# A change to a kernel

A Trainium2 kernel in raw Bass. Each change is traced through the code before it is run; then its result is given, and at the end why.

## The inputs

From the reference program:

~~~python
kernel_name = 'mk_prb_d1_jaxref_r4_c3cc49'
_drawn_inputs = setup_inputs
def setup_inputs(seed: int=0):
    np.random.seed(seed)
    _w = jnp.asarray
    def _L0_attn_setup():
        import jax, jax.numpy as jnp
        import numpy as np
        N_HEAD = 16
        N_EMBED = 512
        N_BLOCK = 512
        THETA = 10000.0
        def _rope_cos_sin(n_head, head_dim):
            freqs = THETA ** (-(jnp.arange(0, head_dim, 2, dtype=jnp.float32) / head_dim))
            t = jnp.arange(n_head, dtype=jnp.float32)
            ang = jnp.outer(t, freqs)
            return (jnp.cos(ang)[None, :, None, :], jnp.sin(ang)[None, :, None, :])
        def _apply_rope(x, cos, sin):
            B, H, T, hd = x.shape
            xp = x.reshape(B, H, T, hd // 2, 2)
            a, b = (xp[..., 0], xp[..., 1])
            out = jnp.stack([a * cos - b * sin, a * sin + b * cos], axis=-1)
            return out.reshape(B, H, T, hd)
        key = jax.random.key(seed)
        ks = jax.random.split(key, 5)
        E = N_EMBED
        x = jax.random.normal(ks[0], (2, 512, E), dtype=jnp.float32)
        s = 1.0 / np.sqrt(E)
        w_attn = jax.random.normal(ks[1], (E, 3 * E), dtype=jnp.float32) * s
        b_attn = jnp.zeros((3 * E,), dtype=jnp.float32)
        w_proj = jax.random.normal(ks[2], (E, E), dtype=jnp.float32) * s
        b_proj = jnp.zeros((E,), dtype=jnp.float32)
        return {'x': x, 'w_attn': w_attn, 'b_attn': b_attn, 'w_proj': w_proj, 'b_proj': b_proj}
    _L0_attn_in = _L0_attn_setup()
    def _L0_ffn_setup():
        import jax, jax.numpy as jnp
        import numpy as np
        TOP_K = 2
        key = jax.random.key(seed)
        k1, k2, k3, k4 = jax.random.split(key, 4)
        B, S, H, I, E = (2, 256, 512, 352, 8)
        hidden_states = jax.random.normal(k1, (B, S, H), dtype=jnp.float32)
        gate_w = jax.random.normal(k2, (E, H), dtype=jnp.float32) * (1.0 / np.sqrt(H))
        w1 = jax.random.normal(k3, (E, 2 * I, H), dtype=jnp.float32) * (1.0 / np.sqrt(H))
        w2 = jax.random.normal(k4, (E, H, I), dtype=jnp.float32) * (1.0 / np.sqrt(I))
        return {'hidden_states': hidden_states, 'gate_w': gate_w, 'w1': w1, 'w2': w2}
    _L0_ffn_in = _L0_ffn_setup()
    _d = {'L0_attn_x': _L0_attn_in['x'], 'L0_attn_w_attn': _L0_attn_in['w_attn'], 'L0_attn_b_attn': _L0_attn_in['b_attn'], 'L0_attn_w_proj': _L0_attn_in['w_proj'], 'L0_attn_b_proj': _L0_attn_in['b_proj'], 'L0_ffn_gate_w': _L0_ffn_in['gate_w'], 'L0_ffn_w1': _L0_ffn_in['w1'], 'L0_ffn_w2': _L0_ffn_in['w2']}
    _x0 = _d['L0_attn_x']
    _d['L0_attn_x'] = jax.random.normal(jax.random.fold_in(jax.random.key(seed), 1), (2, 1024, 512), dtype=_x0.dtype)
    del _x0
    return _d
def setup_inputs(seed=0):
    import zlib
    import numpy as np
    out = dict(_drawn_inputs(seed))
    spreads = {'L0_attn_b_attn': (0.0, 0.8), 'L0_attn_b_proj': (0.0, 0.1)}
    factors = {}
    for name, (base, spread) in spreads.items():
        noise = np.random.default_rng([zlib.crc32(name.encode()), seed]).standard_normal(out[name].shape)
        drawn = base * np.exp(spread * noise) if base else spread * noise
        out[name] = jnp.asarray(drawn.astype(out[name].dtype))
    for name, factor in factors.items():
        out[name] = (out[name] * factor).astype(out[name].dtype)
    return out
~~~

## The kernel

This version passes the check below. Parts that the changes do not touch are left out, as marked.

~~~python
import concourse.bass as bass
from concourse import mybir
from contextlib import ExitStack
F32 = mybir.dt.float32
F32R = mybir.dt.float32r
BF16 = mybir.dt.bfloat16
U32 = mybir.dt.uint32
I32 = mybir.dt.int32
ALU = mybir.AluOpType
ACT = mybir.ActivationFunctionType
AX = mybir.AxisListType
P = 128
B, S, D = 2, 1024, 512
T = B * S
H, HD = 16, 32
DK = D // P
CH = 512
NCH = T // CH
TPC = CH // P
NT = T // P
E, I, TOPK = 8, 352, 2
HG = P // HD
NG = H // HG
QK_TILES = 2 * NG
# ... lines 25 to 29 left out
def as_f32(ap):
    return ap.bitcast(F32)
class Memory:
    def __init__(self, nc, ctx):
        self.nc, self.ctx = nc, ctx
    def sbuf(self, name, shape, dtype):
        return self.ctx.enter_context(self.nc.sbuf_tensor(name, shape, dtype))
    def psum(self, name, shape, dtype=F32):
        return self.ctx.enter_context(self.nc.psum_tensor(name, shape, dtype))
    def sem(self, name):
        return self.ctx.enter_context(self.nc.semaphore(name))
def project_qkv(nc, keep, scratch, x, w_attn, bias_qk, bias_qk_pair, bias_v, gate_t, rope_cos, rope_sin,
                rope_cos_col, rope_sin_col):
    ctx = ExitStack()
    with ctx:
# ... lines 45 to 50 left out
        turned = m.sbuf("turned", [P, DK, D], F32)
# ... lines 52 to 73 left out
        xn = m.sbuf("xn", [P, TPC, D], F32)
        ident, logits = m.sbuf("ident", [P, P], F32), keep["logits"]
        RING = 6
        banks = [m.psum(f"bank{i}", [P, CH]) for i in range(RING)]
        USES = DK + 1 + TPC + QK_TILES + 1
# ... lines 79 to 93 left out
        pool_chain = m.sem("pool_chain")
# ... lines 95 to 116 left out
        def _(sp):
# ... lines 118 to 124 left out
            with sp.Fori(0, NCH) as c:
                sp.wait_ge(xn_done, (c + 1) * TPC)
                sp.dma_start(xn_view[bass.ds(c, 1)].rearrange("c p a d -> (c p) a d"), xn[:]).then_inc(xn_stored, 16)
                for a in range(TPC):
                    sp.wait_ge(v_ready, c * TPC + (a + 1))
                    sp.dma_start(v_view[:, bass.ds(c * TPC + a, 1), :], st_v[:, a:a + 1, :]).then_inc(v_free[a], 16)
                for i in range(QK_TILES):
                    sp.wait_ge(st_ready, c * QK_TILES + (i + 1))
                    sp.dma_start(qk_hi_view[i, :, bass.ds(c * CH, CH)], as_f32(st_hi[:, i % STG, :])).then_inc(st_free[i % STG], 16)
                    sp.dma_start(qk_lo_view[i, :, bass.ds(c * CH, CH)], as_f32(st_lo[:, i % STG, :])).then_inc(st_free[i % STG], 16)
# ... lines 135 to 141 left out
        def _(pool):
            nc.gpsimd.memset(ident[:], 0.0).then_inc(pool_chain, 1)
            pool.wait_ge(pool_chain, 1)
# ... lines 145 to 150 left out
            for i, (lo, hi) in enumerate(parts[1:]):
                w = w_raw[:, :, lo:hi]
                pair = w.rearrange("p k (n two) -> p k n two", two=2)
# ... lines 154 to 159 left out
                last.then_inc(pool_chain, 1)
                done += 1
                pool.wait_ge(pool_chain, done)
                for k in range(DK):
                    last = nc.gpsimd.tensor_tensor(w[:, k, :], w[:, k, :], cos_row[:], ALU.mult)
                last.then_inc(pool_chain, 1)
                done += 1
                pool.wait_ge(pool_chain, done)
                nc.gpsimd.tensor_tensor(w, w, turned[:], ALU.add).then_inc(pool_chain, 1)
                done += 1
                pool.wait_ge(pool_chain, done)
                nc.gpsimd.tensor_copy(w_hi[:, :, lo:hi], w).then_inc(pool_chain, 1)
                done += 1
                pool.wait_ge(pool_chain, done)
                nc.gpsimd.tensor_tensor(w_lo[:, :, lo:hi], w, as_f32(w_hi[:, :, lo:hi]), ALU.subtract).then_inc(wqk_done, 1)
            for c in range(1, NCH):
                pool.wait_ge(rstd_done, 2)
                pool.wait_ge(bank_full, (c - 1) * USES + DK)
                pool.wait_ge(xn_stored, c * 16)
                for a in range(TPC):
                    t = c * TPC + a
                    nc.gpsimd.tensor_scalar(xn[:, a, :], x_raw[:, t, :], mean_var[:, t, 0:1], rstd[:, t:t + 1],
                                            ALU.subtract, ALU.mult).then_inc(xn_done, 1)
        @block.scalar
        def _(act):
# ... lines 185 to 192 left out
            for i in (1, 0, 2):
                lo, hi = parts[i]
                act.dma_start(w_raw[:, :, lo:hi], w_view[:, :, lo:hi]).then_inc(w_in[i], 16)
# ... lines 196 to 199 left out
            nc.scalar.copy(gate_hi[:], gate_raw[:]).then_inc(whi_done, 1)
# ... lines 201 to 210 left out
            nc.scalar.copy(w_hi[:, :, 2 * D:3 * D], w_raw[:, :, 2 * D:3 * D]).then_inc(whi_done, 1)
            act.wait_ge(bias_done, 1)
            with act.Fori(0, NCH) as c:
                for k in range(DK):
                    act.wait_ge(bank_full, c * USES + (k + 1))
                    nc.scalar.copy(xt_hi[:, k, :], banks[k % RING][:]).then_inc(hi_done, 1)
                for i in range(QK_TILES):
                    u = U_QK + i
                    act.wait_ge(bank_full, c * USES + (u + 1))
# ... lines 220 to 223 left out
        def _(dve):
            n = [0]
            def link(ins):
                n[0] += 1
                ins.then_inc(chain, 1)
                dve.wait_ge(chain, n[0])
            def invert(lo, hi, number):
                r, v, t = rstd[:, lo:hi], mean_var[:, lo:hi, 1], newton[:, lo:hi]
                dve.wait_ge(root_done, number)
# ... lines 233 to 237 left out
                dve.wait_ge(rstd_done, number)
# ... lines 239 to 255 left out
            nc.vector.tensor_tensor(gate_lo[:], gate_raw[:], as_f32(gate_hi[:]), ALU.subtract).then_inc(wlo_done, 1)
            dve.wait_ge(whi_done, 2)
            nc.vector.tensor_tensor(w_lo[:, :, 2 * D:3 * D], w_raw[:, :, 2 * D:3 * D], as_f32(w_hi[:, :, 2 * D:3 * D]),
                                    ALU.subtract).then_inc(wlo_done, 1)
# ... lines 260 to 264 left out
            with dve.Fori(0, NCH) as c:
                HI = DK + QK_TILES
                for k in range(DK):
                    dve.wait_ge(hi_done, c * HI + (k + 1))
                    nc.vector.tensor_tensor(xt_lo[:, k, :], banks[k % RING][:], as_f32(xt_hi[:, k, :]),
                                            ALU.subtract).then_inc(bank_free, 1)
                u = U_GATE
                dve.wait_ge(bank_full, c * USES + (u + 1))
                nc.vector.tensor_copy(logits_t[0:E, :], banks[u % RING][0:E, :]).then_inc(bank_free, 1)
                for a in range(TPC):
                    u = U_V + a
                    dve.wait_ge(bank_full, c * USES + (u + 1))
                    dve.wait_ge(v_free[a], (c + 1) * 16)
                    nc.vector.tensor_tensor(st_v[:, a, :], banks[u % RING][:], bias_v_row[:], ALU.add).then_inc(v_ready, 1)
                for i in range(QK_TILES):
                    u = U_QK + i
                    dve.wait_ge(hi_done, c * HI + (DK + i + 1))
                    nc.vector.scalar_tensor_tensor(st_lo[:, i % STG, :], banks[u % RING][:], bias_rot[:, i:i + 1],
                                                   as_f32(st_hi[:, i % STG, :]), ALU.add, ALU.subtract).then_inc(st_ready, 1)
                u = U_LT
                dve.wait_ge(bank_full, c * USES + (u + 1))
                nc.vector.tensor_copy(logits[:, bass.ds(c * TPC, TPC), :],
                                      banks[u % RING][:].rearrange("p (a q) -> p a q", q=P)[:, :, 0:E]).then_inc(bank_free, 1)
        @block.tensor
        def _(pe):
# ... lines 290 to 292 left out
            def claim(c, u):
                if u >= RING:
                    sem, per, number = reads[u - RING]
                    pe.wait_ge(sem, c * per + number + (sem is bank_free))
                else:
                    pe.wait_ge(bank_free, c * (DK + 2) + 1)
# ... lines 299 to 306 left out
            with pe.Fori(0, NCH) as c:
# ... lines 308 to 324 left out
                for i in range(QK_TILES):
                    u = U_QK + i
                    if i % NG == 0:
                        pe.wait_ge(wqk_done, i // NG + 1)
# ... lines 329 to 338 left out
def route(nc, keep, scratch):
    ctx = ExitStack()
    with ctx:
# ... lines 342 to 346 left out
        before = m.sbuf("before", [P, P], BF16)
# ... lines 348 to 364 left out
        place = m.sbuf("place", [P, NT, E], F32)
# ... lines 366 to 371 left out
        consts, pool_chain = m.sem("consts_r"), m.sem("pool_chain_r")
        chain, shift_done, exp_done = m.sem("chain_r"), m.sem("shift_done_r"), m.sem("exp_done_r")
# ... lines 374 to 376 left out
        def _(pool):
            nc.gpsimd.iota(iota_e[:], pattern=[[1, E]], base=0, channel_multiplier=0,
                           allow_small_or_imprecise_dtypes=True).then_inc(consts, 1)
            nc.gpsimd.iota(iota_rows[:], pattern=[[P, NT]], base=0, channel_multiplier=0,
                           allow_small_or_imprecise_dtypes=True).then_inc(consts, 1)
            nc.gpsimd.iota(iota_tile[:], pattern=[[1, SLOT_TILES]], base=0, channel_multiplier=0,
                           allow_small_or_imprecise_dtypes=True).then_inc(consts, 1)
            pool.wait_ge(consts, 3)
            nc.gpsimd.memset(ones[:], 1.0).then_inc(consts, 1)
            nc.gpsimd.memset(before[:], 0.0).then_inc(pool_chain, 1)
            pool.wait_ge(pool_chain, 1)
            nc.gpsimd.affine_select(out=before[:], in_=before[:], compare_op=ALU.is_ge, fill=1.0, base=0,
                                    pattern=[[-1, P]], channel_multiplier=1).then_inc(consts, 1)
        @block.scalar
        def _(act):
            act.wait_ge(shift_done, 1)
            nc.scalar.activation(expd[:], shifted[:], ACT.Exp).then_inc(exp_done, 1)
        @block.tensor
        def _(pe):
            pe.wait_ge(consts, 5)
            pe.wait_ge(both_done, 1)
            rows = both[:].rearrange("p a e -> p (a e)")
            nc.tensor.matmul(rank_ps[:, 0:NT * E], before[:], rows, start=True, stop=True).then_inc(counted, 1)
            nc.tensor.matmul(total_ps[:, 0:NT * E], ones[:], rows, start=True, stop=True).then_inc(counted, 1)
        @block.vector
        def _(dve):
            n = [0]
            def link(ins):
                n[0] += 1
                ins.then_inc(chain, 1)
# ... lines 407 to 411 left out
            V.tensor_tensor(shifted[:], logits[:], per_tile(top1[:]), ALU.subtract).then_inc(shift_done, 1)
            dve.wait_ge(exp_done, 1)
# ... lines 414 to 423 left out
            dve.wait_ge(consts, 5)
# ... lines 425 to 452 left out
            V.tensor_copy(keep["slot"][:], slot_f[:])
# ... lines 454 to 458 left out
def experts(nc, keep, scratch, x, w_proj, b_proj, w1_t, w2_t):
    ctx = ExitStack()
    with ctx:
# ... lines 462 to 467 left out
        ident = m.sbuf("ident3", [P, P], F32)
        RES = 4
        res = m.sbuf("res", [P, RES, D], F32)
        rows = m.sbuf("rows", [P, 2, D], F32)
# ... lines 472 to 478 left out
        down = [m.psum(f"down{r}", [P, CH]) for r in range(2)]
        ident_done, pool_chain = m.sem("ident3_done"), m.sem("pool_chain3")
# ... lines 481 to 484 left out
        biased, proj_full, res_done = m.sem("biased"), m.sem("proj_full"), m.sem("res_done")
        rows_in = [m.sem(f"rows_in{r}") for r in range(2)]
        y_out = [m.sem(f"y_out{r}") for r in range(2)]
        turned, turned_read = m.sem("rows_turned"), m.sem("rows_t_done")
# ... lines 489 to 491 left out
        x_rows = x.rearrange("b (a p) d -> (b a) p d", p=P)
        res_rows = scratch["res"].rearrange("(a p) d -> a p d", p=P)
        in_rows = scratch["routed"].rearrange("(a p) d -> a p d", p=P)
        y_rows = scratch["y"].rearrange("(a p) d -> a p d", p=P)
        block = ctx.enter_context(nc.Block())
        def run_tiles(engine, tile):
            for i in range(4):
                tile(i, i % 2, i // 2)
            with engine.Fori(2, (SLOT_TILES - 1) // 2) as pairs:
# ... lines 501 to 503 left out
        def past(i, least):
            return not isinstance(i, int) or i >= least
        def early(i):
            return isinstance(i, int) and i < 2
        @block.sync
        def _(sp):
            sp.dma_start(wp[:], w_proj.rearrange("(g p) d -> p g d", p=P)).then_inc(wp_in, 16)
            for a in range(NT + 2):
                if a < NT:
# ... lines 513 to 515 left out
                    sp.dma_start(res[:, r, :], x_rows[a]).then_inc(res_in[r], 16)
                if a >= 2:
                    sp.wait_ge(res_done, a - 1)
                    sp.dma_start(res_rows[a - 2], res[:, (a - 2) % RES, :]).then_inc(res_out[(a - 2) % RES], 16)
            def tile(i, r, half):
                if not early(i):
                    sp.wait_ge(turned, i - 1)
                sp.dma_start(rows[:, r:r + 1, :], in_rows[bass.ds(i, 1)].rearrange("a p d -> p a d")).then_inc(rows_in[r], 16)
# ... lines 524 to 527 left out
        def _(pool):
            nc.gpsimd.memset(ident[:], 0.0).then_inc(pool_chain, 1)
            pool.wait_ge(pool_chain, 1)
            nc.gpsimd.affine_select(out=ident[:], in_=ident[:], compare_op=ALU.not_equal, fill=1.0, base=0,
                                    pattern=[[-1, P]], channel_multiplier=1).then_inc(ident_done, 1)
            pool.wait_ge(bp_in, 16)
            for a in range(NT):
                pool.wait_ge(res_in[a % RES], 16 * (a // RES + 1))
                nc.gpsimd.tensor_tensor(res[:, a % RES, :], res[:, a % RES, :], bp[:], ALU.add).then_inc(biased, 1)
            for e in range(E):
                pool.wait_ge(weights_in[e], 3 * 16)
                pool.sem_inc(expert_ready, 1)
            def tile(i, r, half):
                pool.wait_ge(y_read, i + 1)
                pool.dma_start(y_rows[bass.ds(i, 1)].rearrange("a p d -> p a d"), y[:, r:r + 1, :]).then_inc(y_out[r], 16)
            run_tiles(pool, tile)
            pool.wait_ge(y_out[0], 16 * ((SLOT_TILES + 1) // 2))
            pool.wait_ge(y_out[1], 16 * (SLOT_TILES // 2))
        @block.scalar
        def _(act):
# ... lines 548 to 554 stand in the diff
            def rows_to_sbuf(i, r):
                act.wait_ge(turned, i + 1)
                if not early(i):
                    act.wait_ge(gu_full, 2 * (i - 1))
                nc.scalar.copy(rows_t[r][:], turn_ps[:]).then_inc(turned_read, 1)
            def y_to_sbuf(i, r, half):
                act.wait_ge(y_full, i + 1)
                if not early(i):
                    act.wait_ge(y_out[r], half * 16)
                nc.scalar.copy(y[:, r, :], down[r][:]).then_inc(y_read, 1)
            def tile(i, r, half):
                if past(i, 2):
                    y_to_sbuf(i - 2, r, half - 1)
                act.wait_ge(gu_full, i * 2 + 1)
                if past(i, 1):
                    act.wait_ge(hidden_done, i)
                nc.scalar.activation(gated[:], gu[r][0][:, 0:I], ACT.Silu).then_inc(silu_done, 1)
                if not (isinstance(i, int) and i == SLOT_TILES - 1):
# ... lines 573 to 578 left out
        def _(dve):
            for a in range(NT):
                dve.wait_ge(proj_full, a + 1)
                dve.wait_ge(biased, a + 1)
                nc.vector.tensor_tensor(res[:, a % RES, :], gu[a % 2][0][:], res[:, a % RES, :], ALU.add).then_inc(res_done, 1)
# ... lines 584 to 589 left out
            def tile(i, r, half):
                if not (isinstance(i, int) and i == 0):
# ... lines 592 to 600 left out
        def _(pe):
            pe.wait_ge(wp_in, 16)
            for a in range(NT):
                if a >= 2:
                    pe.wait_ge(res_done, a - 1)
                for g in range(NG):
                    last = nc.tensor.matmul(gu[a % 2][0][:], o_t[:, g, a * P:(a + 1) * P], wp[:, g, :],
                                            start=(g == 0), stop=(g == NG - 1))
                last.then_inc(proj_full, 1)
            pe.wait_ge(ident_done, 1)
            pe.wait_ge(res_done, NT)
            def turn_rows(i, r, half):
                pe.wait_ge(rows_in[r], (half + 1) * 16)
                if not (isinstance(i, int) and i == 0):
                    pe.wait_ge(turned_read, i)
                for k in range(DK):
                    last = nc.tensor.transpose(turn_ps[:, k * P:(k + 1) * P], rows[:, r, k * P:(k + 1) * P], ident[:])
                last.then_inc(turned, 1)
            def up(i, r, e, j):
                for k in range(DK):
                    last = nc.tensor.matmul(gu[r][j][:, 0:I], rows_t[r][:, k * P:(k + 1) * P],
                                            w1[:, bass.ds(e, 1), k, j * I:(j + 1) * I].rearrange("p o n -> p (o n)"),
# ... lines 623 to 642 left out
            def tile(i, r, half):
                if past(i, 2):
                    before = expert_of(i - 2)
                e = expert_of(i)
                if past(i, 2):
                    down_product(i - 2, r, before)
# ... lines 649 to 655 left out
                if not (isinstance(i, int) and i == SLOT_TILES - 1):
# ... lines 657 to 663 left out
def combine(nc, keep, scratch, out):
    RINGS = 4
    ctx = ExitStack()
    with ctx:
        m = Memory(nc, ctx)
        first = m.sbuf("first", [P, RINGS, D], F32)
        second = m.sbuf("second", [P, RINGS, D], F32)
        total = m.sbuf("total_out", [P, RINGS, D], F32)
        weight, slot = keep["weight"], keep["slot"]
        got = [[m.sem(f"got{j}{r}") for r in range(RINGS)] for j in range(TOPK)]
# ... lines 674 to 676 left out
        res_rows = scratch["res"].rearrange("(a p) d -> a p d", p=P)
# ... lines 678 to 680 left out
        def _(pool):
            for a in range(NT):
# ... lines 683 to 685 left out
                for j, row in enumerate((first, second)):
                    pool.indirect_dma_start(out=row[:, r, :], out_offset=None, in_=scratch["y"],
                                            in_offset=bass.IndirectOffsetOnAxis(ap=slot[:, j, a:a + 1], axis=0)).then_inc(got[j][r], 16)
# ... lines 689 to 695 left out
                    sp.dma_start(total[:, r, :], res_rows[a]).then_inc(res_in[r], 16)
                if a >= 2:
                    sp.wait_ge(both_added, a - 1)
                    sp.dma_start(out_rows[a - 2], total[:, (a - 2) % RINGS, :]).then_inc(stored[(a - 2) % RINGS], 16)
            for s in stored:
                sp.wait_ge(s, 16 * NT // RINGS)
        @block.vector
        def _(dve):
            for a in range(NT):
                r, nth = a % RINGS, 16 * (a // RINGS + 1)
                dve.wait_ge(res_in[r], nth)
                dve.wait_ge(got[0][r], nth)
                nc.vector.scalar_tensor_tensor(total[:, r, :], first[:, r, :], weight[:, 0, a:a + 1], total[:, r, :],
                                               ALU.mult, ALU.add).then_inc(one_added, 1)
                dve.wait_ge(got[1][r], nth)
# ... lines 711 to 810 stand in the diff
            nc.gpsimd.affine_select(out=mask_m[:], in_=mask_m[:], compare_op=ALU.is_ge, fill=NEG, base=0,
                                    pattern=[[-1, P]], channel_multiplier=1).then_inc(consts, 1)
# ... lines 813 to 980 stand in the diff
        "qk_hi": nc.dram_tensor("qk_hi", [2 * D, T], F32).ap(),
        "qk_lo": nc.dram_tensor("qk_lo", [2 * D, T], F32).ap(),
        "v": nc.dram_tensor("v_all", [T, D], F32).ap(),
        "routed": nc.dram_tensor("routed", [SLOT_TILES * P, D], F32).ap(),
        "y": nc.dram_tensor("y_all", [SLOT_TILES * P, D], F32).ap(),
        "res": nc.dram_tensor("res_all", [T, D], F32).ap(),
        "xn": nc.dram_tensor("xn_all", [T, D], F32).ap(),
    }
    ctx = ExitStack()
    with ctx:
        m = Memory(nc, ctx)
        keep = {"logits": m.sbuf("logits", [P, NT, E], F32)}
        project_qkv(nc, keep, scratch, x, w_attn, bias_qk, bias_qk_pair, bias_v, gate_t, rope_cos, rope_sin,
                    rope_cos_col, rope_sin_col)
        keep["slot"] = m.sbuf("slot", [P, TOPK, NT], U32)
        keep["weight"] = m.sbuf("weight", [P, TOPK, NT], F32)
        keep["tile_expert"] = m.sbuf("tile_expert", [1, SLOT_TILES], I32)
        keep["o_t"] = m.sbuf("o_t", [P, NG, T], F32)
        route(nc, keep, scratch)
        attend(nc, keep, scratch)
        experts(nc, keep, scratch, x, w_proj, b_proj, w1_t, w2_t)
        combine(nc, keep, scratch, out)
def kernel(L0_attn_x, L0_attn_w_attn, L0_attn_b_attn, L0_attn_w_proj, L0_attn_b_proj, L0_ffn_gate_w, L0_ffn_w1, L0_ffn_w2):
# ... lines 1004 to 1006 left out
    half = HD // 2
    freqs = np.float32(10000.0) ** (-(np.arange(0, HD, 2, dtype=np.float32) / np.float32(HD)))
# ... lines 1009 to 1015 left out
    pair = b_qk.reshape(-1, 2)[:, ::-1].reshape(-1)
    laid_out = {
        "x": L0_attn_x, "w_attn": L0_attn_w_attn, "bias_qk": columns(b_qk), "bias_qk_pair": columns(pair),
# ... lines 1019 to 1029 left out
    args.append(nc.dram_tensor("out_0", (B, S, D), F32, kind="ExternalOutput").ap())
# ... lines 1031 to 1033 left out
~~~

## The check

Each version is built for the chip and then run in the instruction-level simulator with its race detector on. The run must end, and the outputs must be finite and agree with the reference within bounds. A version can fail by a data race, a semaphore race, a deadlock, NaN or inf, wrong values, a read of memory that it has not written, or a refusal by the build. The simulator fills memory that was never written with NaN and refuses most reads of bytes that still belong to an earlier tile.

## Change 1, to the kernel above

~~~diff
--- before.py
+++ after.py
@@ -548,7 +548,7 @@
             act.dma_start(bp[:], b_proj.partition_broadcast(P)).then_inc(bp_in, 16)
             for e in range(E):
                 if e:
-                    act.wait_ge(res_done, 2 * e)
+                    act.wait_ge(res_done, min(3 * e, NT))
                 act.dma_start(w1[:, e], w1_t[e].rearrange("(k p) n -> p k n", p=P)).then_inc(weights_in[e], 16)
                 act.dma_start(w2[:, e, 0:2, :], w2_t[e, 0:2 * P, :].rearrange("(k p) n -> p k n", p=P)).then_inc(weights_in[e], 16)
                 act.dma_start(w2[0:I - 2 * P, e, 2, :], w2_t[e, 2 * P:I, :]).then_inc(weights_in[e], 16)
@@ -711,100 +711,129 @@
                 dve.wait_ge(one_added, a + 1)
                 nc.vector.scalar_tensor_tensor(total[:, r, :], second[:, r, :], weight[:, 1, a:a + 1], total[:, r, :],
                                                ALU.mult, ALU.add).then_inc(both_added, 1)
-def attend(nc, keep, scratch, extra=None):
-    ROUNDS = B * NG
+def attend(nc, keep, scratch):
+    PAIR = 2
+    PAIRS = HG // PAIR
+    SETS = B * PAIRS
+    ROUNDS = NG * SETS
     TQ = S // P
+    NC = S // CH
     STACK = 3 * HD + 2
-    steps = [(c, pair, j) for c in range(S // CH) for pair in range(HG // 2) for j in range((c + 1) * TPC)]
+    steps = [(c, j) for c in range(NC) for j in range((c + 1) * TPC)]
     NS = len(steps)
-    units = [(h, i, c) for h in range(HG) for i in range(TQ) for c in range(i // TPC + 1)]
+    units = [(h, i, c) for h in range(PAIR) for i in range(TQ) for c in range(i // TPC + 1)]
     NU = len(units)
-    FIRST, PER = 5, 3
-    USES = NU + 2
-    TURN = FIRST + (NU + PER - 1) // PER
+    PER = NU // NS
+    RING = 3
+    TURN_STEP = 2
+    TURN_AT = TURN_STEP * PER
+    TURN_BANK = TURN_AT % RING
+    def place(u):
+        return u + (u >= TURN_AT)
+    def bank_at(at):
+        return 1 if at == NU else at % RING
+    def bank_before(at, turned):
+        back, bank = 0, bank_at(at)
+        while True:
+            at -= 1
+            if at < 0:
+                back, at = back + 1, NU
+            if bank_at(at) == bank and (turned or at != TURN_AT):
+                return back, at
     ctx = ExitStack()
     with ctx:
         m = Memory(nc, ctx)
-        q_st = [m.sbuf(f"q_stack{b}", [P, HG, S], F32R) for b in range(B)]
-        k_st = [m.sbuf(f"k_stack{b}", [P, HG, S], F32R) for b in range(B)]
-        v_st = [m.sbuf(f"v_ones{b}", [P, TQ, HG, 2 * HD], F32) for b in range(B)]
+        q_st = [m.sbuf(f"q_stack{i}", [P, PAIR, S], F32R) for i in range(SETS)]
+        k_st = [m.sbuf(f"k_stack{i}", [P, PAIR, S], F32R) for i in range(SETS)]
+        v_st = [m.sbuf(f"v_ones{i}", [P, TQ, PAIR, 2 * HD], F32) for i in range(SETS)]
         PR = 3
-        probs = m.sbuf("probs", [P, PR, 2, CH], F32)
-        o_raw = m.sbuf("o_raw", [P, 2, CH], F32)
-        sums = m.sbuf("sums", [P, 2, CH], F32)
-        inv = m.sbuf("inv", [P, 2, CH], F32)
-        mx = m.sbuf("mx", [P, HG, TQ], F32)
-        mx_far = m.sbuf("mx_far", [P, HG, TQ - TPC], F32)
-        row_hi = m.sbuf("row_hi", [HG * TQ, P], F32R)
-        row_lo = m.sbuf("row_lo", [HG * TQ, P], F32R)
+        probs = m.sbuf("probs", [P, PR, PAIR, CH], F32)
+        o_raw = m.sbuf("o_raw", [P, NC, CH], F32)
+        sums = m.sbuf("sums", [P, NC, CH], F32)
+        inv = m.sbuf("inv", [P, NC, CH], F32)
+        mx = [m.sbuf(f"mx{i}", [P, PAIR, TQ], F32) for i in range(2)]
+        mx_far = m.sbuf("mx_far", [P, PAIR, TQ - TPC], F32)
+        row_hi = m.sbuf("row_hi", [PAIR * TQ, P], F32R)
+        row_lo = m.sbuf("row_lo", [PAIR * TQ, P], F32R)
         ident = m.sbuf("ident2", [P, P], F32)
         ident16 = m.sbuf("ident16", [P, P], BF16)
         mask_m = m.sbuf("mask_m", [P, P], BF16)
         mask_t = m.sbuf("mask_t", [P, P], BF16)
+        XR = 4
+        x_rows = m.sbuf("x_rows", [P, XR, D], F32)
         o_t = keep["o_t"]
-        st = [[m.psum(f"scores_t{r}{h}", [P, CH]) for h in range(2)] for r in range(2)]
-        ot = [m.psum(f"o_acc{r}", [P, CH]) for r in range(2)]
-        mb = [m.psum(f"maxima{r}", [P, CH]) for r in range(2)]
-        x_rows = m.sbuf("x_rows", [P, 2, D], F32)
-        x_rows_in = [m.sem(f"x_rows_in{r}") for r in range(2)]
-        scattered = [m.sem(f"scattered{r}") for r in range(2)]
-        xn_rows = scratch["xn"].rearrange("(a p) d -> a p d", p=P)
-        consts = m.sem("consts")
-        minus_ones = m.sem("minus_ones")
-        pool_chain = m.sem("pool_chain2")
-        loaded = [m.sem(f"stack_in{b}") for b in range(B)]
+        scores_t = [m.psum(f"scores_t{r}", [P, CH]) for r in range(RING)]
+        o_acc = [m.psum(f"o_acc{c}", [P, CH]) for c in range(NC)]
+        mb = [m.psum(f"maxima{r}", [P, CH]) for r in range(RING)]
+        x_rows_in = [m.sem(f"x_rows_in{r}") for r in range(XR)]
+        scattered = [m.sem(f"scattered{r}") for r in range(XR)]
+        blank, consts, minus_ones = m.sem("blank"), m.sem("consts"), m.sem("minus_ones")
+        loaded = [m.sem(f"stack_in{i}") for i in range(SETS)]
         row_in = m.sem("row_in")
         m_full = m.sem("m_full")
         m_free = m.sem("m_free")
-        mx_done = m.sem("mx_done")
-        far_done = m.sem("far_done")
-        row_hi_done = m.sem("row_hi_done")
+        mx_done, turned = m.sem("mx_done"), m.sem("mx_turned")
+        row_hi_done, row_lo_done = m.sem("row_hi_done"), m.sem("row_lo_done")
         st_full = m.sem("st_full")
         exp_done = m.sem("exp_done")
         pv_done = m.sem("pv_done")
-        ot_free = m.sem("ot_free")
+        o_read = m.sem("o_read")
         norm_done = m.sem("norm_done")
         inv_done = m.sem("inv_done")
-        LOADS = 6 + TQ
+        QUARTERS = TPC
+        LOADS = 6 + PAIR
+        NORMS = NC * QUARTERS
         def stack_rows(name):
             return scratch[name].rearrange("(r h d) t -> r d h t", r=2, d=HD)
-        v_rows = scratch["v"].rearrange("(a p) (h d) -> p a h d", p=P, d=HD)
+        v_rows = scratch["v"].rearrange("(a p) (h d) -> h p a d", p=P, d=HD)
+        xn_rows = scratch["xn"].rearrange("(a p) d -> a p d", p=P)
         block = ctx.enter_context(nc.Block())
+        def run_rounds(engine, round_):
+            round_(0, 0, 0)
+            with engine.Fori(0, NG - 1) as g:
+                for s in range(1, SETS + 1):
+                    round_(g * SETS + s, s % SETS, g + s // SETS)
+            for s in range(1, SETS):
+                round_((NG - 1) * SETS + s, s, NG - 1)
+        def below(n, number):
+            return n < number if isinstance(n, int) else number > 1
         @block.sync
         def _(sp):
-            for s, n in ((m_free, 2), (exp_done, 4), (pv_done, 3), (ot_free, 2), (norm_done, 8)):
+            for s, n in ((exp_done, RING), (pv_done, PR), (o_read, NC), (norm_done, NORMS)):
                 sp.sem_inc(s, n)
-            def load(g, b):
-                heads, toks = bass.ds(g * HG, HG), slice(b * S, (b + 1) * S)
-                for part, r, (hi0, hi1, lo) in ((q_st[b], 0, (0, 2, 1)), (k_st[b], 1, (0, 1, 2))):
+            def load(i, g):
+                b, pair = i // PAIRS, i % PAIRS
+                toks = slice(b * S, (b + 1) * S)
+                for part, r, (hi0, hi1, lo) in ((q_st[i], 0, (0, 2, 1)), (k_st[i], 1, (0, 1, 2))):
                     for at, name in ((hi0, "qk_hi"), (lo, "qk_lo"), (hi1, "qk_hi")):
-                        sp.dma_start(as_f32(part[at * HD:(at + 1) * HD, :, :]), stack_rows(name)[r, :, heads, toks]).then_inc(loaded[b], 16)
-                for a in range(TQ):
-                    sp.dma_start(v_st[b][:, a, :, 0:HD], v_rows[:, b * TQ + a, heads, :]).then_inc(loaded[b], 16)
-            def rows(n, b):
-                sp.wait_ge(m_free, n * USES + (USES + 2))
+                        sp.dma_start(as_f32(part[at * HD:(at + 1) * HD, :, :]),
+                                     stack_rows(name)[r, :, bass.ds(g * HG + pair * PAIR, PAIR), toks]).then_inc(loaded[i], 16)
+                for h in range(PAIR):
+                    src = v_rows[bass.ds(g * HG + pair * PAIR + h, 1), :, b * TQ:(b + 1) * TQ, :]
+                    sp.dma_start(v_st[i][:, :, h, 0:HD], src.rearrange("o p a d -> (o p) a d")).then_inc(loaded[i], 16)
+            def rows(n, i):
+                sp.wait_ge(row_lo_done, n + 1)
                 for at, row in ((3 * HD, row_hi), (3 * HD + 1, row_lo)):
-                    sp.dma_start(as_f32(q_st[b][at:at + 1, :, :].rearrange("o h (i t) -> o (h i) t", t=P)),
+                    sp.dma_start(as_f32(q_st[i][at:at + 1, :, :].rearrange("o h (i t) -> o (h i) t", t=P)),
                                  as_f32(row[:])).then_inc(row_in, 16)
-            load(0, 0)
-            load(0, 1)
+            def round_(n, i, g):
+                if below(n, ROUNDS - 3):
+                    if not (isinstance(n, int) and n == 0):
+                        sp.wait_ge(pv_done, n * NS + PR)
+                    load((i + 3) % SETS, g + (i + 3) // SETS)
+                if below(n, ROUNDS - 1):
+                    rows(n + 1, (i + 1) % SETS)
+            for i in range(3):
+                load(i, 0)
             rows(0, 0)
-            with sp.Fori(0, NG - 1) as g:
-                for b in range(B):
-                    n = g * B + b
-                    rows(n + 1, 1 - b)
-                    sp.wait_ge(pv_done, n * NS + (NS + 3))
-                    load(g + 1, b)
-            rows(ROUNDS - 1, 1)
+            run_rounds(sp, round_)
         @block.gpsimd
         def _(pool):
-            nc.gpsimd.memset(ident[:], 0.0).then_inc(pool_chain, 1)
-            nc.gpsimd.memset(ident16[:], 0.0).then_inc(pool_chain, 1)
-            nc.gpsimd.memset(mask_m[:], 0.0).then_inc(pool_chain, 1)
-            nc.gpsimd.memset(mask_t[:], 0.0).then_inc(pool_chain, 1)
-            for b in range(B):
-                nc.gpsimd.memset(v_st[b][:, :, :, HD:2 * HD], 1.0).then_inc(consts, 1)
-            pool.wait_ge(pool_chain, 4)
+            for t in (ident, ident16, mask_m, mask_t):
+                nc.gpsimd.memset(t[:], 0.0).then_inc(blank, 1)
+            for i in range(SETS):
+                nc.gpsimd.memset(v_st[i][:, :, :, HD:2 * HD], 1.0).then_inc(consts, 1)
+            pool.wait_ge(blank, 4)
             for t in (ident, ident16):
                 nc.gpsimd.affine_select(out=t[:], in_=t[:], compare_op=ALU.not_equal, fill=1.0, base=0,
                                         pattern=[[-1, P]], channel_multiplier=1).then_inc(consts, 1)
@@ -813,168 +842,184 @@
             nc.gpsimd.affine_select(out=mask_t[:], in_=mask_t[:], compare_op=ALU.is_ge, fill=NEG, base=0,
                                     pattern=[[1, P]], channel_multiplier=-1).then_inc(consts, 1)
             for a in range(NT):
-                r = a % 2
-                if a >= 2:
-                    pool.wait_ge(scattered[r], 16 * TOPK * (a // 2))
+                r = a % XR
+                if a >= XR:
+                    pool.wait_ge(scattered[r], 16 * TOPK * (a // XR))
                 pool.dma_start(x_rows[:, r, :], xn_rows[a]).then_inc(x_rows_in[r], 16)
-                pool.wait_ge(x_rows_in[r], 16 * (a // 2 + 1))
+                pool.wait_ge(x_rows_in[r], 16 * (a // XR + 1))
                 for j in range(TOPK):
                     pool.indirect_dma_start(out=scratch["routed"], out_offset=bass.IndirectOffsetOnAxis(
                         ap=keep["slot"][:, j, a:a + 1], axis=0), in_=x_rows[:, r, :], in_offset=None).then_inc(scattered[r], 16)
             for s in scattered:
-                pool.wait_ge(s, 16 * TOPK * NT // 2)
+                pool.wait_ge(s, 16 * TOPK * NT // XR)
         @block.scalar
         def _(act):
             def row_high(n):
-                act.wait_ge(m_full, n * (NU + 1) + (NU + 1))
+                act.wait_ge(turned, n + 1)
                 if not (isinstance(n, int) and n == 0):
                     act.wait_ge(row_in, n * 32)
-                nc.scalar.copy(row_hi[:], mb[NU % 2][0:HG * TQ, 0:P]).then_inc(row_hi_done, 1)
-            def round_(n, b, more):
-                for k, (c, pair, j) in enumerate(steps):
+                nc.scalar.copy(row_hi[:], mb[TURN_BANK][0:PAIR * TQ, 0:P]).then_inc(row_hi_done, 1)
+            def o_out(n, i, c, h, row):
+                at = (i % PAIRS * PAIR + h) * HD
+                to = (o_raw, sums)[row][at:at + HD, c, :]
+                if h == 0 and row == 0:
+                    act.wait_ge(pv_done, n * NS + ((c + 1) * (c + 2) // 2 * TPC + PR))
+                    if i % PAIRS == 0:
+                        act.wait_ge(norm_done, n * (NORMS // PAIRS) + (c + 1) * QUARTERS)
+                ins = nc.scalar.copy(to, o_acc[c][(2 * h + row) * HD:(2 * h + row + 1) * HD, :])
+                if h == 1 and row == 1:
+                    ins.then_inc(o_read, 1)
+            def round_(n, i, g):
+                for k, (c, j) in enumerate(steps):
                     w = min(CH, (c + 1) * CH - j * P)
-                    r, slot = k % 2, k % PR
-                    for h in range(2):
-                        act.wait_ge(st_full, n * (2 * NS) + (2 * k + h + 1))
-                        act.wait_ge(pv_done, n * NS + (k + 1))
-                        nc.scalar.activation(probs[:, slot, h, 0:w], st[r][h][:, 0:w], ACT.Exp).then_inc(exp_done, 1)
-                    for e, (ce, pe_, je) in enumerate(steps):
-                        if je == (ce + 1) * TPC - 1 and (k == e + 1 or (k == e == NS - 1)):
-                            o_out(n, ce, pe_, e)
-                    if more and k == TURN:
+                    for h in range(PAIR):
+                        e = PAIR * k + h
+                        act.wait_ge(st_full, n * (PAIR * NS) + (e + 1))
+                        if h == 0:
+                            act.wait_ge(pv_done, n * NS + (k + 1))
+                        nc.scalar.activation(probs[:, k % PR, h, 0:w], scores_t[e % RING][:, 0:w], ACT.Exp).then_inc(exp_done, 1)
+                        if k in (1, 2) and not (isinstance(n, int) and n == 0):
+                            o_out(n - 1, (i - 1) % SETS, 1, k - 1, h)
+                        if k in (TPC + 1, TPC + 2):
+                            o_out(n, i, 0, k - TPC - 1, h)
+                    if k == TURN_STEP and below(n, ROUNDS - 1):
                         row_high(n + 1)
-            def o_out(n, c, pair, e):
-                seg = 2 * c + pair
-                act.wait_ge(pv_done, n * NS + (e + 4))
-                act.wait_ge(norm_done, n * 8 + (4 * c + 4))
-                for h in range(2):
-                    at = (2 * pair + h) * HD
-                    nc.scalar.copy(o_raw[at:at + HD, c, :], ot[seg % 2][2 * HD * h:2 * HD * h + HD, :])
-                    last = nc.scalar.copy(sums[at:at + HD, c, :], ot[seg % 2][2 * HD * h + HD:2 * HD * (h + 1), :])
-                last.then_inc(ot_free, 1)
             row_high(0)
-            with act.Fori(0, NG - 1) as g:
-                for b in range(B):
-                    round_(g * B + b, b, True)
-            round_(ROUNDS - 2, 0, True)
-            round_(ROUNDS - 1, 1, False)
+            run_rounds(act, round_)
+            for h in range(PAIR):
+                for row in range(2):
+                    o_out(ROUNDS - 1, SETS - 1, 1, h, row)
         @block.vector
         def _(dve):
-            def unit(n, u):
-                h, i, c = units[u]
-                w = min(CH, (i + 1) * P - c * CH)
-                dve.wait_ge(m_full, n * (NU + 1) + (u + 1))
-                to = mx[:, h, i:i + 1] if c == 0 else mx_far[:, h, i - TPC:i - TPC + 1]
-                nc.vector.tensor_reduce(to, mb[u % 2][:, 0:w], AX.X, ALU.max).then_inc(m_free, 1)
-            def join(n):
-                dve.wait_ge(m_free, n * USES + (NU + 2))
-                nc.vector.tensor_tensor(mx[:, :, TPC:TQ], mx[:, :, TPC:TQ], mx_far[:], ALU.max).then_inc(mx_done, 1)
+            def unit(n, i, u):
+                h, t, c = units[u]
+                w = min(CH, (t + 1) * P - c * CH)
+                dve.wait_ge(m_full, n * NU + (u + 1))
+                to = mx[i % 2][:, h, t:t + 1] if c == 0 else mx_far[:, h, t - TPC:t - TPC + 1]
+                nc.vector.tensor_reduce(to, mb[bank_at(place(u))][:, 0:w], AX.X, ALU.max).then_inc(m_free, 1)
+            def join(n, i):
+                dve.wait_ge(m_free, n * NU + NU)
+                far = mx[i % 2][:, :, TPC:TQ]
+                nc.vector.tensor_tensor(far, far, mx_far[:], ALU.max).then_inc(mx_done, 1)
             def row_low(n):
                 dve.wait_ge(row_hi_done, n + 1)
-                if not (isinstance(n, int) and n == 0):
-                    dve.wait_ge(row_in, n * 32)
-                nc.vector.tensor_tensor(row_lo[:], mb[NU % 2][0:HG * TQ, 0:P], as_f32(row_hi[:]), ALU.subtract).then_inc(m_free, 2)
-            def norm(n, g, b, c, q):
-                cols = slice(q * P, (q + 1) * P)
-                dve.wait_ge(ot_free, n * 4 + (2 * c + 2 + 2))
-                dve.wait_ge(norm_done, n * 8 + (4 * c + q + 1))
+                nc.vector.tensor_tensor(row_lo[:], mb[TURN_BANK][0:PAIR * TQ, 0:P], as_f32(row_hi[:]), ALU.subtract).then_inc(row_lo_done, 1)
+            def norm(n, i, g, c, q):
+                b, cols = i // PAIRS, slice(q * P, (q + 1) * P)
+                number = (n - 1) * (NORMS // PAIRS) + (c * QUARTERS + q + 1)
+                dve.wait_ge(o_read, n * NC + (c + 1 + NC))
+                dve.wait_ge(norm_done, number)
                 nc.vector.reciprocal(inv[:, c, cols], sums[:, c, cols]).then_inc(inv_done, 1)
-                dve.wait_ge(inv_done, n * 8 + (4 * c + q + 1))
+                dve.wait_ge(inv_done, number)
                 nc.vector.scalar_tensor_tensor(o_t[:, bass.ds(g, 1), b * S + c * CH + q * P:b * S + c * CH + (q + 1) * P],
                                                o_raw[:, c:c + 1, cols], SCALE, inv[:, c:c + 1, cols], ALU.mult, ALU.mult).then_inc(norm_done, 1)
-            def round_(n, g, b, more):
+            def round_(n, i, g):
                 for k in range(NS):
-                    if more:
-                        for u in range((k - FIRST) * PER, (k - FIRST + 1) * PER):
-                            if 0 <= u < NU:
-                                unit(n + 1, u)
-                        if k == TURN - 1:
-                            join(n + 1)
-                    if 9 <= k < 13:
-                        norm(n, g, b, 0, k - 9)
-                if more:
-                    row_low(n + 1)
-                for q in range(4):
-                    norm(n, g, b, 1, q)
-            for b in range(B):
-                nc.vector.memset(as_f32(k_st[b][3 * HD:STACK, :, :]), -1.0).then_inc(minus_ones, 1)
+                    if k == TURN_STEP + 1 and below(n, ROUNDS - 1):
+                        row_low(n + 1)
+                    if below(n, ROUNDS - 2):
+                        for u in range(k * PER, (k + 1) * PER):
+                            unit(n + 2, (i + 2) % SETS, u)
+                    if i % PAIRS == PAIRS - 1 and TPC + 4 <= k:
+                        norm(n, i, g, 0, k - TPC - 4)
+                    if i % PAIRS == 0 and TPC + 1 <= k <= TPC + 4 and not (isinstance(n, int) and n == 0):
+                        norm(n - 1, (i - 1) % SETS, g - (i == 0), 1, k - TPC - 1)
+                if below(n, ROUNDS - 2):
+                    join(n + 2, (i + 2) % SETS)
+            for i in range(SETS):
+                nc.vector.memset(as_f32(k_st[i][3 * HD:STACK, :, :]), -1.0).then_inc(minus_ones, 1)
             for u in range(NU):
-                unit(0, u)
-            join(0)
-            row_low(0)
-            with dve.Fori(0, NG - 1) as g:
-                for b in range(B):
-                    round_(g * B + b, g, b, True)
-            round_(ROUNDS - 2, NG - 1, 0, True)
-            round_(ROUNDS - 1, NG - 1, 1, False)
+                unit(0, 0, u)
+            join(0, 0)
+            for u in range(NU):
+                if u == TURN_AT + 2:
+                    row_low(0)
+                unit(1, 1, u)
+            join(1, 1)
+            run_rounds(dve, round_)
+            for q in range(QUARTERS):
+                norm(ROUNDS - 1, SETS - 1, NG - 1, 1, q)
         @block.tensor
         def _(pe):
-            def unit(n, b, u):
-                h, i, c = units[u]
-                w = min(CH, (i + 1) * P - c * CH)
-                diag = i // TPC == c
-                pe.wait_ge(m_free, n * USES + max(u + 1, 2))
-                out = mb[u % 2]
-                last = nc.tensor.matmul(out[:, 0:w], q_st[b][0:3 * HD, h, i * P:(i + 1) * P],
-                                        k_st[b][0:3 * HD, h, c * CH:c * CH + w], start=True, stop=not diag)
+            def claim(n, at):
+                back, before = bank_before(at, not (isinstance(n, int) and n == 0))
+                if isinstance(n, int) and n < back:
+                    return
+                if before == TURN_AT:
+                    pe.wait_ge(row_lo_done, n - back)
+                else:
+                    number = before - (before > TURN_AT) + 1
+                    pe.wait_ge(m_free, min(n * NU - back * NU + number, ROUNDS * NU) if isinstance(n, int) else n * NU + (number - back * NU))
+            def unit(n, i, u):
+                h, t, c = units[u]
+                w = min(CH, (t + 1) * P - c * CH)
+                diag = t // TPC == c
+                claim(n, place(u))
+                out = mb[bank_at(place(u))]
+                last = nc.tensor.matmul(out[:, 0:w], q_st[i][0:3 * HD, h, t * P:(t + 1) * P],
+                                        k_st[i][0:3 * HD, h, c * CH:c * CH + w], start=True, stop=not diag)
                 if diag:
                     last = nc.tensor.matmul(out[:, w - P:w], ident16[:], mask_m[:], start=False, stop=True)
                 last.then_inc(m_full, 1)
-            def turn(n):
+            def turn(n, i, frame):
                 pe.wait_ge(mx_done, n + 1)
-                pe.wait_ge(m_free, n * USES + (NU + 1))
-                nc.tensor.transpose(mb[NU % 2][0:HG * TQ, 0:P], mx[:].rearrange("p h i -> p (h i)"), ident[:]).then_inc(m_full, 1)
-            def scores(n, b, k):
-                c, pair, j = steps[k]
+                claim(frame, TURN_AT)
+                nc.tensor.transpose(mb[TURN_BANK][0:PAIR * TQ, 0:P], mx[i % 2][:].rearrange("p h i -> p (h i)"), ident[:]).then_inc(turned, 1)
+            def scores(n, i, k, h):
+                c, j = steps[k]
                 t0 = max(c * CH, j * P)
                 w = (c + 1) * CH - t0
                 diag = j >= c * TPC
-                pe.wait_ge(exp_done, n * (2 * NS) + (2 * k + 2))
-                for h in range(2):
-                    out = st[k % 2][h]
-                    head = 2 * pair + h
-                    last = nc.tensor.matmul(out[:, 0:w], k_st[b][0:STACK, head, j * P:(j + 1) * P],
-                                            q_st[b][0:STACK, head, t0:t0 + w], start=True, stop=not diag)
-                    if diag:
-                        last = nc.tensor.matmul(out[:, 0:P], ident16[:], mask_t[:], start=False, stop=True)
-                    last.then_inc(st_full, 1)
-            def values(n, b, k):
-                c, pair, j = steps[k]
+                e = PAIR * k + h
+                pe.wait_ge(exp_done, n * (PAIR * NS) + (e + 1))
+                out = scores_t[e % RING]
+                last = nc.tensor.matmul(out[:, 0:w], k_st[i][0:STACK, h, j * P:(j + 1) * P],
+                                        q_st[i][0:STACK, h, t0:t0 + w], start=True, stop=not diag)
+                if diag:
+                    last = nc.tensor.matmul(out[:, 0:P], ident16[:], mask_t[:], start=False, stop=True)
+                last.then_inc(st_full, 1)
+            def values(n, i, k):
+                c, j = steps[k]
                 w = min(CH, (c + 1) * CH - j * P)
-                seg = 2 * c + pair
                 if j == 0:
-                    pe.wait_ge(ot_free, n * 4 + (seg + 1))
-                pe.wait_ge(exp_done, n * (2 * NS) + (2 * k + 2 + 4))
-                for h in range(2):
-                    last = nc.tensor.matmul(ot[seg % 2][2 * HD * h:2 * HD * (h + 1), CH - w:CH], v_st[b][:, j, 2 * pair + h, :],
+                    pe.wait_ge(o_read, n * NC + (c + 1))
+                pe.wait_ge(exp_done, n * (PAIR * NS) + (PAIR * (k + 1) + RING))
+                for h in range(PAIR):
+                    last = nc.tensor.matmul(o_acc[c][2 * HD * h:2 * HD * (h + 1), CH - w:CH], v_st[i][:, j, h, :],
                                             probs[:, k % PR, h, 0:w], start=(j == 0), stop=(j == (c + 1) * TPC - 1))
                 last.then_inc(pv_done, 1)
-            def round_(n, g, b, more):
-                pe.wait_ge(row_in, n * 32 + 32)
-                scores(n, b, 0)
+            def round_(n, i, g):
+                if below(n, ROUNDS - 2):
+                    pe.wait_ge(loaded[(i + 2) % SETS], (g + ((i + 2) // SETS + 1)) * 16 * LOADS)
                 for k in range(NS):
-                    if k + 1 < NS:
-                        scores(n, b, k + 1)
-                    if more:
-                        if k == FIRST:
-                            pe.wait_ge(loaded[1 - b], (g + b + 1) * 16 * LOADS)
-                        for u in range((k - FIRST) * PER, (k - FIRST + 1) * PER):
-                            if 0 <= u < NU:
-                                unit(n + 1, 1 - b, u)
-                        if k == TURN:
-                            turn(n + 1)
-                    values(n, b, k)
-            pe.wait_ge(consts, 6)
-            pe.wait_ge(minus_ones, 2)
+                    if k == TURN_STEP and below(n, ROUNDS - 1):
+                        turn(n + 1, (i + 1) % SETS, n + 2)
+                    for h in range(PAIR):
+                        if k + 1 < NS:
+                            scores(n, i, k + 1, h)
+                        elif below(n, ROUNDS - 1):
+                            if h == 0:
+                                pe.wait_ge(row_in, n * 32 + 64)
+                            scores(n + 1, (i + 1) % SETS, 0, h)
+                        if below(n, ROUNDS - 2):
+                            unit(n + 2, (i + 2) % SETS, k * PER + h)
+                    values(n, i, k)
+            pe.wait_ge(consts, SETS + 4)
+            pe.wait_ge(minus_ones, SETS)
             pe.wait_ge(loaded[0], 16 * LOADS)
             for u in range(NU):
                 unit(0, 0, u)
-            turn(0)
-            with pe.Fori(0, NG - 1) as g:
-                for b in range(B):
-                    round_(g * B + b, g, b, True)
-            round_(ROUNDS - 2, NG - 1, 0, True)
-            round_(ROUNDS - 1, NG - 1, 1, False)
+            pe.wait_ge(loaded[1], 16 * LOADS)
+            for u in range(NU):
+                if u == TURN_AT:
+                    turn(0, 0, 1)
+                unit(1, 1, u)
+            pe.wait_ge(row_in, 32)
+            for h in range(PAIR):
+                scores(0, 0, 0, h)
+            nc.disable_value_cache = True
+            run_rounds(pe, round_)
+            nc.disable_value_cache = False
 def attention_and_experts(nc, x, w_attn, bias_qk, bias_qk_pair, bias_v, w_proj, b_proj, gate_t, w1_t, w2_t,
                           rope_cos, rope_sin, rope_cos_col, rope_sin_col, out):
     scratch = {
~~~

### Trace

1. Hunks in order.
- `experts`, ACT: the weight-load throttle on `res_done` goes from `2 * e` to `min(3 * e, NT)`.
- `attend` head: rounds of one head pair. SETS=4, ROUNDS=16, NS=12, NU=24, PER=2, RING=3, TURN_AT=4, TURN_BANK=1. Buffers become four stacks, two `mx`, four `x_rows` slots. PSUM is 3 `scores_t` + 2 `o_acc` + 3 `mb`.
- SP: `load`, `rows`, `round_`, `run_rounds`, seeds without `m_free`.
- Pool: `blank`, `consts`, XR=4 scatter ring.
- ACT: `row_high`, spread `o_out`. DVE: `unit`, `join`, `row_low`, `norm`. PE: `claim`, `unit`, `turn`, `scores`, `values`.

2. Throttle. Waits are 3, 6, 9, 12, 15, 16, 16 and `res_done` ends at NT=16. Could ACT block its own producers? The increment needs `proj_full` (PE, `wp`), `biased` (Pool, `bp_in`) and `res_in`. The `bp` load is issued before this loop, so all sixteen can happen. Closed.

3. Space and names. PSUM is eight 2 KiB banks, exactly what the Trainium skill's PSUM page gives per partition. Stacks keep their total (32+32+16 KiB); `x_rows` adds 4 KiB. `extra` is dropped and the caller passes three arguments. No sum is needed for such growth.

4. Trips. `run_rounds` gives 0; then `g*4+s`, s=1..4, g=0..2, making 1..12; then 13, 14, 15. `below(expr, 13..15)` returns True, correct for 1..12. Set index is n%4 in each case.

5. Loads. LOADS=6+2, so 128 per set per group. PE at round n waits `(g + ((i+2)//SETS+1))*16*LOADS` for frame n+2: n=0 gives 128 on set 2, n=2 gives 256 on set 0. SP round n loads frame n+3 over set (n-1)%4 after `pv_done >= n*12+3`, which is three seeds plus every values step through round n-1. Are older readers done? The Trainium skill's TensorE page says matmuls start and complete in program order, so that round's units and scores are done too. Round 12 loads frame 15, the last. The V source `[1, P, TQ, HD]` folds to `[P, TQ, HD]`, matching `v_st[i][:, :, h, 0:HD]`; ones fill the other half and are never overwritten.

6. Maxima banks. Positions are 0..24, position 4 being the transpose; unit 23 sits at 24, forced to bank 1. Frame start, at=0: the search goes back to 21 (bank 0), so number 21, unit 20. At=1 finds 24, number 24. At=2 finds 23. Position 24 finds 22, number 22. Frame 0 skips the absent transpose: at=7 finds at=1. Each claim therefore names the last read of its bank. Position 7 in later frames waits `row_lo_done >= n`; frame n+2 runs in round n, where `turn(n+1)` has row count n+2. It matches.
- Last: round 14 calls `turn(15, 3, 16)`; `min(16*24+2, 384)`=384, all units read. No overshoot.

7. Does the row path lock up? PE round n, k=2 needs `mx_done >= n+2`, made by `join(n+1)` at the end of DVE round n-1, or the prologue. It needs m_free (n+2)*24+2, made at DVE k=0. ACT's `row_high(n+1)` comes after step 2's exponents, whose scores PE issued at k=1. DVE's `row_low(n+1)` precedes units 6 and 7 at k=3, and PE unit 6 is the first to need it. In the prologue PE turns at u=4, and DVE runs `row_low(0)` at u=6. No cycle.

8. `row_low` lost its `row_in` wait. Could it overwrite `row_lo` under the earlier DMA? It waits `row_hi_done >= n+1`, and ACT released that only after `row_in >= n*32`, both DMAs of row n-1 complete. The order carries through. The next rows DMA starts only after `row_lo_done`, so two generations never share `row_in`. PE's `n*32+64` is rows 0..n+1; last value 14*32+64=512.

9. `mx[i % 2]`: unit(n+2) overwrites the buffer that `turn(n)` read. DVE waits `m_full` for that unit; PE issued it after `turn(n)`. `join` waits all 24 `m_free` of its frame before reading `mx_far`. Ordered.

10. Scores. Exp seed 3. Score G waits G+1, so exponents through G-3 are done, the last user of bank G%3; 24%3=0 keeps it across rounds. PE at k=11 issues scores for round n+1 before `values(n, 11)`. Its second head needs only the current step's first exponent, so it can go. `probs`: step k waits `pv_done >= 12n+k+1`, leaving steps through k-3 read; slot k%3.

11. Output. `o_out` arguments are (n, i, c, h, row): k=1 copies head 0, k=2 head 1 for the previous round's c=1; k=5, 6 do c=0. The pv targets are 12n+7 and 12n+15, that is 4 and 12 steps plus seeds. `values` at c=0, k=0 waits o_read 2n+1, so (n-1, c=0) was copied; at k=4, 2n+2, so (n-1, c=1), which ACT copies at k=2. No PSUM overlap and no circular wait. ScalarE is strict FIFO by the skill, so the last copy's increment follows the rest.

12. Norm numbering. Odd n only: n=1 gives 1..8, n=3 gives 9..16, n=15 gives 57..64. Its `norm_done` wait less seed 8 means the same `inv` slot was consumed. ACT at n=2, c=0 waits 12: four real norms, run in DVE round 1, k=8..11. At c=1 it waits 16: norms of round 2, k=5..8, before ACT's copy in round 3. Pair 1 writes other partitions and follows in ACT order. o_read for n=1, c=0 is 5: seeds 2 plus three copies. `g - (i == 0)` names the right group for n-1, so every o_t column is written, round 15 in the epilogue.

13. Constants and Pool. `consts` reaches 4+4=8=SETS+4; `minus_ones` 4. Four blanks precede the selects. XR ring: slot a%4 is reused after 32*(a//4); the final wait is 128 with four uses. Seeds come from SP in single increments, and each engine's own increment follows a wait that needs the seed, so no threshold has two meanings. The effect of `nc.disable_value_cache` in the builder is not printed.

14. Forecast: a pass. The riskiest new access is the transpose into `mb[1]` between units of frame n+2. `claim(frame, TURN_AT)` before it and `pe.wait_ge(row_lo_done, n - back)` after it close that. What remains open is builder behaviour around the value cache and loop expressions.

Verdict before the run: it passes the check (chance of passing: 84 in 100).

### Result

The version passed the check.

## Why change 1 passed

A near version deadlocked:

~~~text
DeadlockException: Deadlock detected!
simulate(): machine quiescent with 52 timeline(s) still parked — deadlock:
  core 0 I-1022: parked on SemWait { wait: SyncWait { sync_type: semaphore, id: 167, ant_name: Some("row_lo_done"), wait_mode: sem_ge_imm, wait_value: Some(1), wait_reg: None }, receive_overhead_ns: 0 }
  core 0 I-1372: parked on SemWait { wait: SyncWait { sync_type: semaphore, id: 168, ant_name: Some("st_full"), wait_mode: sem_ge_imm, wait_value: Some(1), wait_reg: None }, receive_overhead_ns: 4 }
[cut]
~~~

From that version to this one (the hunks that bear on the fault; 2 others are left out):

~~~diff
--- before.py
+++ after.py
@@ -916,9 +916,9 @@
             def round_(n, i, g):
                 for k in range(NS):
+                    if k == TURN_STEP + 1 and below(n, ROUNDS - 1):
+                        row_low(n + 1)
                     if below(n, ROUNDS - 2):
                         for u in range(k * PER, (k + 1) * PER):
                             unit(n + 2, (i + 2) % SETS, u)
-                    if k == TURN_STEP + 2 and below(n, ROUNDS - 1):
-                        row_low(n + 1)
                     if i % PAIRS == PAIRS - 1 and TPC + 4 <= k:
                         norm(n, i, g, 0, k - TPC - 4)
@@ -933,7 +933,7 @@
             join(0, 0)
             for u in range(NU):
-                unit(1, 1, u)
                 if u == TURN_AT + 2:
                     row_low(0)
+                unit(1, 1, u)
             join(1, 1)
             run_rounds(dve, round_)
@@ -943,14 +943,12 @@
         def _(pe):
             def claim(n, at):
-                first = isinstance(n, int) and n <= 1
-                back, before = bank_before(at, not (first and n == 0))
-                if first and n == 1 and back and before == TURN_AT:
-                    assert False
-                if first and n - back < 0:
+                back, before = bank_before(at, not (isinstance(n, int) and n == 0))
+                if isinstance(n, int) and n < back:
                     return
                 if before == TURN_AT:
                     pe.wait_ge(row_lo_done, n - back)
                 else:
-                    pe.wait_ge(m_free, (n - back) * NU + (before - (before > TURN_AT) + 1))
+                    number = before - (before > TURN_AT) + 1
+                    pe.wait_ge(m_free, min(n * NU - back * NU + number, ROUNDS * NU) if isinstance(n, int) else n * NU + (number - back * NU))
             def unit(n, i, u):
                 h, t, c = units[u]
~~~

The easiest break is the maxima bank that the transpose shares with the units. Position 4 holds `turn`; unit 6 sits at position 7, also bank 1. From frame 1 on, its `claim` therefore waits `row_lo_done`, so DVE must run `row_low` before it waits for unit 6's `m_full`. In the prologue, `if u == TURN_AT + 2: row_low(0)` now precedes `unit(1, 1, u)`. In the rounds, `row_low(n + 1)` at `TURN_STEP + 1` precedes units 6 and 7 at k=3.

The near version ran `unit(1, 1, 6)` first. PE waited `row_lo_done` >= 1 for that unit, while DVE waited for the unit before making the first `row_lo_done`. The message shows exactly a wait for `row_lo_done` >= 1, and one for `st_full` >= 1, so no score had finished: the stop lies in the prologue. I-1022 is likely PE or SP, since `rows(0, 0)` waits the same value.

Two later stops also stood there, not run. Its `row_low` at k=4 came after unit 6 in every round with units. Its `claim(16, TURN_AT)` asked `m_free` for 386, though only 16*24=384 increments exist; `min(..., ROUNDS * NU)` now caps it. The rule, from the code: a wait must not need, through another engine, an increment that is queued behind it on its own engine.

On a chip. No chip run of this version is shown, and a pass in the simulator leaves that open.

The trace in hindsight. Step 7 decided it: it placed `row_low(0)` at u=6, without saying that it comes ahead of unit 6 there, and `row_low(n + 1)` ahead of units 6 and 7, which is the order whose reverse deadlocked. Step 6 adds the cap, 386 cut to 384. Its bank counts recount correctly: numbers 21, 24, 23 and 22. Step 13 left `nc.disable_value_cache` open because its effect is not printed. The pass settles that, and the loop expressions of step 14, for the simulator only. The row, norm and output thresholds of steps 8, 11 and 12 also recount as written.

To carry over. When a software-pipelined kernel puts a transpose in a bank ring, check that the engine freeing that bank does so before it waits for the next unit placed there, in the prologue, in the loop and at the last frame, where the threshold must not exceed the total increments.
